# A change to a kernel

A Trainium2 kernel in raw Bass. Each change is traced through the code before it is run; then its result is given, and at the end why.

## The inputs

From the reference program:

~~~python
kernel_name = 'mk_vit_tower_postln_d2_tok_img1024_r4_d89858'
~~~

The reference program's inputs, by name, type and shape:

~~~text
x: float32 [16, 96, 96, 3]
L0_tok_W_proj: float32 [256, 768]
L0_tok_b_proj: float32 [256]
L0_tok_pos_emb: float32 [36, 256]
L0_attn_Wk: float32 [256, 256]
L0_attn_Wq: float32 [256, 256]
L0_attn_Wv: float32 [256, 256]
L0_attn_Wu: float32 [256, 256]
L0_attn_kln_w: float32 [16]
L0_attn_kln_b: float32 [16]
L0_attn_qln_w: float32 [16]
L0_attn_qln_b: float32 [16]
L0_ffn_cn_w1: float32 [256, 256]
L0_ffn_cn_b1: float32 [256]
L0_ffn_cn_w2: float32 [256, 128]
L0_ffn_cn_b2: float32 [128]
L0_ffn_cn_w3: float32 [128, 64]
L0_ffn_cn_b3: float32 [64]
L0_ffn_cn_w4: float32 [64, 1]
L0_ffn_cn_b4: float32 [1]
L0_ffn_gc_w1: float32 [256, 128]
L0_ffn_gc_b1: float32 [128]
L0_ffn_gc_w2: float32 [128, 64]
L0_ffn_gc_b2: float32 [64]
L0_ffn_gc_w3: float32 [64, 1]
L0_ffn_gc_b3: float32 [1]
L0_ffn_adaptive_range: float32 [1]
L1_attn_Wq: float32 [256, 256]
L1_attn_bq: float32 [256]
L1_attn_Wk: float32 [256, 256]
L1_attn_bk: float32 [256]
L1_attn_Wv: float32 [256, 256]
L1_attn_bv: float32 [256]
L1_attn_Wo: float32 [256, 256]
L1_attn_bo: float32 [256]
L1_ffn_Wr: float32 [256, 64]
L1_ffn_br: float32 [64]
L1_ffn_Wup: float32 [64, 256, 64]
L1_ffn_bup: float32 [64, 64]
L1_ffn_Wgate: float32 [64, 256, 64]
L1_ffn_bgate: float32 [64, 64]
L1_ffn_Wdown: float32 [64, 64, 256]
L1_ffn_bdown: float32 [64, 256]
~~~

## The kernel

This version passes the check below. Parts that the changes do not touch are left out, as marked.

~~~python
from contextlib import ExitStack
import numpy as np
# ... lines 3 to 8 stand in the diff
P = 128
B, SEQ, E = 16, 36, 256
NT = B * SEQ
HALF = NT // 2
EC = E // P
KD = 768 // P
HEADS, HD = 16, 16
HPC = P // HD
# ... lines 17 to 20 left out
TT, TTN = 96, 6
NX, XH = 64, 64
XP = NX // 2
GROUP = 64
NG = NT // GROUP
BUDGET = NG * 16
# ... lines 27 to 33 stand in the diff
    at = 0
    def put(name, a):
        nonlocal at
        full = np.zeros((P, a.shape[1]), np.float32)
        full[:a.shape[0]] = a
        CST[name] = (at, a.shape[1])
        parts.append(full)
# ... lines 41 to 43 left out
    put("ident", np.eye(P, dtype=np.float32))
    put("center", np.eye(P, dtype=np.float32) - same_head / HD)
    put("head_mean", same_head / HD)
    put("all_mean", np.full((P, P), 1.0 / E, np.float32))
    put("ones", np.ones((P, P), np.float32))
    put("same_half", (p[:, None] // NX == p[None, :] // NX).astype(np.float32))
    put("same_expert", (p[:, None] % NX == p[None, :] % NX).astype(np.float32))
    put("to_both", (p[:, None] == p[None, :] % NX).astype(np.float32))
    put("to_second", ((p[:, None] + NX) == p[None, :]).astype(np.float32))
    h = np.arange(E) // HD
# ... lines 54 to 57 left out
    put("head_of", (p[:, None] // HD == np.arange(HPC)[None, :]).astype(np.float32))
# ... lines 59 to 61 left out
    half = HD // 2
# ... lines 63 to 66 left out
    put("before", (np.arange(NX)[None, :] < np.arange(NX)[:, None]).astype(np.float32))
    return np.concatenate(parts, axis=1)
# ... lines 69 to 71 left out
PCOL = {n: i for i, n in enumerate(PAR)}
NPAR = len(PAR)
SHUFFLE = [p - 8 if p % 16 >= 8 else p + 8 for p in range(32)]
def build(nc, d, out):
    ctx = ExitStack()
    with ctx:
        def sb(name, shape, dt=F32):
            return ctx.enter_context(nc.sbuf_tensor(name, shape, dt))
# ... lines 80 to 90 stand in the diff
        br = sb("br", [TT, NX])
# ... lines 92 to 99 stand in the diff
        res = sb("res", [P, EC, NT])
# ... lines 101 to 108 stand in the diff
            if len(shape) == 1:
                return flat
            axes = "abcd"[:len(shape)]
            return flat.rearrange(f"p ({' '.join(axes)}) -> p {' '.join(axes)}",
                                  **{x: k for x, k in zip(axes[1:], shape[1:])})
        patches = part(big, 0, KD, NT)
        w_proj = part(big, KD * NT, KD, E)
        wkc = part(big, KD * (NT + E), 2, EC, E)
        kb = part(big, 0, EC, HPC, NT)
        sq = part(tmp, 0, EC, NT)
        sd = part(tmp, EC * NT, EC, NT)
        rs = part(tmp, 2 * EC * NT, EC, NT)
        scal = sb("scal", [P, 2, HPC])
        xr = sb("xr", [P, 2, EC, TRI * SEQ])
        vm = part(tmp, 0, 2, 2, E, rows=TRI * SEQ)
        ssb = part(tmp, 1024, 2, HEADS, SEQ)
        pt = part(tmp, 2176, 2, NTRI, P, rows=TRI * SEQ)
        osb = part(tmp, 3712, 2, E)
# ... lines 127 to 131 left out
        g1 = part(big, 0, EC, NT)
        g2 = part(big, 2 * NT, NT)
        g3 = part(big, 3 * NT, NT, rows=64)
        th = part(big, 4 * NT, NT)
        co = part(big, 5 * NT, NT)
# ... lines 137 to 142 left out
        nk = NG - 1
        lg = part(tmp, 0, TTN, NX, rows=TT)
        sc = part(tmp, 384, TTN // 2, 2, NX, rows=TT)
        se = part(tmp, 768, HALF)
        wk = part(tmp, 1056, HALF)
        srt = part(tmp, 1344, HALF)
        junk = part(tmp, 1632, NT)
        junk2 = part(tmp, 2208, NT, rows=NX)
        cum = part(tmp, 2208, HALF)
        ine = part(tmp, 2496, HALF)
        mask = part(tmp, 2784, HALF)
        msc = part(tmp, 3072, HALF)
        rden = part(tmp, 3360, HALF)
        ma = cx[0:NX, 0, :]
        mb = cx[0:NX, 1, :]
        dg = kc[0:NX, 0, :].rearrange("p (g e) -> p g e", e=NX)
        gall = kc[0:NX, 1, :]
        eq = part(big, 0, nk, HALF)
        gt = part(big, nk * HALF, nk, HALF)
        lm = sb("lm", [TT, TTN])
        ls = sb("ls", [TT, TTN])
        lr = sb("lr", [TT, TTN])
        st = sb("st", [NX, 2 * NG])
        st2 = sb("st2", [P, 2 * NG])
        rank = sb("rank", [NX, 2 * NG])
        sel = sb("sel", [NX, NG])
        dsel = sb("dsel", [NX, NG])
        dsel2 = sb("dsel2", [P, NG])
        cnt = sb("cnt", [P, 2 * nk])
        base = sb("base", [P, nk])
# ... lines 173 to 182 stand in the diff
        sdf = sb("sdf", [TT, TTN])
        rsf = sb("rsf", [TT, TTN])
        def C(name, rows=P):
            a, n = CST[name]
            return cst[0:rows, a:a + n]
        def par_col(name, rows=P):
            return par[0:rows, PCOL[name]:PCOL[name] + 1]
        ident = C("ident")
        s_ld_cst = sem("s_ld_cst")
        s_ld_par = sem("s_ld_par")
        s_ld_pos = sem("s_ld_pos")
        s_ld_a0k = sem("s_ld_a0k")
        s_ld_a0v = sem("s_ld_a0v")
        s_ld_cn = sem("s_ld_cn")
        s_ld_gc = sem("s_ld_gc")
# ... lines 198 to 205 stand in the diff
        s_tok_psum = sem("s_tok_psum")
        s_h0_ready = sem("s_h0_ready")
        s_kraw = sem("s_kraw")
        s_qraw = sem("s_qraw")
        s_kcopy = sem("s_kcopy")
# ... lines 211 to 237 left out
        s_x_ready = sem("s_x_ready")
# ... lines 239 to 257 left out
        s_lg_sub = sem("s_lg_sub")
        s_lg_exp = sem("s_lg_exp")
        s_sc_ready = sem("s_sc_ready")
        s_tr_psum = sem("s_tr_psum")
        s_se_ready = sem("s_se_ready")
        s_srt_ready = sem("s_srt_ready")
        s_sh_psum = sem("s_sh_psum")
        s_m_ready = sem("s_m_ready")
        s_st_ready = sem("s_st_ready")
        s_st_psum = sem("s_st_psum")
        s_dg_ready = sem("s_dg_ready")
        s_g_psum = sem("s_g_psum")
        s_d_ready = sem("s_d_ready")
        s_d_psum = sem("s_d_psum")
        s_cnt_ready = sem("s_cnt_ready")
        s_cnt_psum = sem("s_cnt_psum")
        s_mk_ready = sem("s_mk_ready")
# ... lines 275 to 283 stand in the diff
        s_yt_psum = sem("s_yt_psum")
        s_out_ready = sem("s_out_ready")
        s_stored = sem("s_stored")
        s_dve_n = sem("s_dve_n")
        s_act_n = sem("s_act_n")
        s_pool_n = sem("s_pool_n")
        s_ld_x = [sem(f"s_ld_x{i}") for i in range(3)]
        s_fb_ld = [sem(f"s_fb_ld{i}") for i in range(FB)]
        block = ctx.enter_context(nc.Block())
        def hs_(half):
            return slice(half * HALF, (half + 1) * HALF)
# ... lines 295 to 297 left out
        def _(sp):
            sp.dma_start(cst[:], d["cst"]).then_inc(s_ld_cst, 16)
            sp.dma_start(par[:], d["par"]).then_inc(s_ld_par, 16)
            sp.dma_start(wa0[:, 0:2], d["wa0"][:, 0:2]).then_inc(s_ld_a0k, 16)
            for i in range(3):
                sp.dma_start(w_proj[:, 2 * i:2 * i + 2], d["w_proj"][:, 2 * i:2 * i + 2]).then_inc(s_ld_x[i], 16)
                sp.dma_start(patches[:, 2 * i:2 * i + 2], d["patches"][:, 2 * i:2 * i + 2]).then_inc(s_ld_x[i], 16)
            sp.dma_start(posb[:], d["pos"]).then_inc(s_ld_pos, 16)
            sp.dma_start(wa0[:, 2:4], d["wa0"][:, 2:4]).then_inc(s_ld_a0v, 16)
            sp.dma_start(cw[:], d["cw"]).then_inc(s_ld_cn, 16)
            sp.dma_start(gw[:], d["gw"]).then_inc(s_ld_gc, 16)
            sp.dma_start(wr[:], d["wr"]).then_inc(s_ld_wr, 16)
            sp.dma_start(br[:], d["br"]).then_inc(s_ld_wr, 16)
# ... lines 311 to 318 stand in the diff
            sp.wait_ge(s_fs_ready, 1)
            for half in range(2):
                sp.dma_start(fs_dram[:, hs_(half)], fst[NX * half:NX * half + NX, :]).then_inc(s_fs_stored, 16)
# ... lines 322 to 328 stand in the diff
            for i in range(TTN):
                sp.wait_ge(s_out_ready, i + 1)
                sp.dma_start(out[i * TT:(i + 1) * TT, :], ofin[:, i, :]).then_inc(s_stored, 16)
            sp.wait_ge(s_stored, 16 * TTN)
        cw1 = cw[:, 0:2 * E].rearrange("p (c n) -> p c n", c=EC)
        cw2 = cw[:, 2 * E:2 * E + 2 * P].rearrange("p (c n) -> p c n", c=EC)
        cw3 = cw[:, 2 * E + 2 * P:2 * E + 2 * P + 64]
        cw4 = cw[0:64, 2 * E + 2 * P + 64:2 * E + 2 * P + 64 + P]
# ... lines 337 to 339 left out
        def layer_in(layer):
            return ha if layer == 0 else hb
        def pass_io(cy):
            return [(hb, res), (res, xc), (xc, res)][cy]
        @block.tensor
        def _(pe):
            def proj(w, x, bank, half_first=True):
                for half in range(2):
                    for c in range(EC):
                        for k in range(EC):
                            ins = pe.matmul(ps[:, bank + 2 * c + half, 0:HALF], w[:, k, c * P:(c + 1) * P],
                                            x[:, k, hs_(half)], start=(k == 0), stop=(k == EC - 1))
# ... lines 352 to 354 left out
            for m in range(2):
                for ci in range(EC):
                    for co_ in range(EC):
                        ins = pe.matmul(ps[:, 4 + m, ci * E + co_ * P:ci * E + co_ * P + P],
                                        wa0[:, m, co_, ci * P:(ci + 1) * P], C("center"), start=True, stop=True)
# ... lines 360 to 381 left out
            def attention(layer):
# ... lines 383 to 398 left out
                else:
                    pe.wait_ge(s_ld_a1, 16)
                    pe.wait_ge(s_x_ready, 4)
# ... lines 402 to 404 left out
                def scores(n, i):
# ... lines 406 to 474 left out
            for cy in range(CYCLES):
                xin, _ = pass_io(cy)
                for half in range(2):
                    u = 2 * cy + half
                    if cy == 0:
                        pe.wait_ge(s_x_ready, half + 1)
                    else:
                        pe.wait_ge(s_f_ready, u - 1)
                    for c in range(EC):
                        for k in range(EC):
                            ins = pe.matmul(ps[:, 4 * half + c, 0:HALF], cw1[:, k, c * P:(c + 1) * P],
                                            xin[:, k, hs_(half)], start=(k == 0), stop=(k == EC - 1))
                    ins.then_inc(s_l1p, 1)
                for half in range(2):
                    pe.wait_ge(s_l1r, 2 * cy + half + 1)
                    for k in range(EC):
                        ins = pe.matmul(ps[:, 4 * half + 2, 0:HALF], cw2[:, k, :], g1[:, k, hs_(half)],
                                        start=(k == 0), stop=(k == EC - 1))
                    ins.then_inc(s_l2p, 1)
                for half in range(2):
                    pe.wait_ge(s_l2r, 2 * cy + half + 1)
                    pe.matmul(ps[0:64, 4 * half + 3, 0:HALF], cw3, g2[:, hs_(half)], start=True, stop=True)\
                      .then_inc(s_l3p, 1)
                for half in range(2):
                    pe.wait_ge(s_l3r, 2 * cy + half + 1)
                    pe.matmul(ps[:, 4 * half, 0:HALF], cw4, g3[:, hs_(half)], start=True, stop=True)\
                      .then_inc(s_l4p, 1)
# ... lines 502 to 507 stand in the diff
                for k in range(EC):
# ... lines 509 to 562 stand in the diff
                    ins = pe.matmul(ps[:, 2 * c + half, 0:HALF], bdown[NX * half:NX * half + NX, c * P:(c + 1) * P],
                                    fst[NX * half:NX * half + NX, :], start=False, stop=True)
            ins.then_inc(s_y_psum, 1)
            pe.wait_ge(s_y_ready, 1)
            for i in range(TTN):
                for c in range(EC):
                    ins = pe.transpose(ps[0:TT, 4 + i // 2, (i % 2) * E + c * P:(i % 2) * E + (c + 1) * P],
                                       res[:, c, i * TT:(i + 1) * TT], ident)
# ... lines 571 to 573 left out
        def _(act):
            act.wait_ge(s_ld_par, 16)
            act.wait_ge(s_ld_cst, 16)
            act.memzero(qt[:, :, NT:NT + QP]).then_inc(s_act_n, 1)
            for m in range(2):
                act.wait_ge(s_w_psum, m + 1)
                act.activation(wkc[:, m].rearrange("p c n -> p (c n)"), ps[:, 4 + m, :], ACT.Copy)\
# ... lines 581 to 585 left out
            def norm(n):
                for half in range(2):
                    act.wait_ge(s_xc_ready, 2 * n + half + 1)
                    act.activation(sq[:, :, hs_(half)], xc[:, :, hs_(half)], ACT.Square).then_inc(s_sqn_ready, 1)
                for half in range(2):
                    act.wait_ge(s_var_psum, 2 * n + half + 1)
                    act.activation(sd[:, 0, hs_(half)], ps[:, 6 + half, 0:HALF], ACT.Sqrt, bias=C("eps"))\
                       .then_inc(s_sdn_ready, 1)
            def attention(layer):
                if layer == 0:
# ... lines 596 to 599 left out
                    for m, (psum, done, buf) in enumerate(((s_kvar, s_sd_k, sq), (s_qvar, s_sd_q, sd))):
# ... lines 601 to 604 left out
                else:
                    for m, (psum, bias, buf) in enumerate(((s_kraw, "bk", kc), (s_qraw, "bq", cx))):
                        act.wait_ge(psum, 2)
                        for c in range(EC):
                            ins = act.activation(halves(buf)[:, c], bank4(4 * m)[:, c], ACT.Identity,
                                                 bias=par_col(bias + ("1" if c else "")))
# ... lines 611 to 619 left out
                def keep_turned(i):
# ... lines 621 to 627 left out
                    if i >= 1:
                        for c in range(EC):
                            dst = cx[:, c, 2 * (i - 1) * SEQ:2 * i * SEQ].rearrange("p (j t) -> p j t", j=2)
                            src = ps[:, 4 + c, 3 * P:4 * P].rearrange("p (j q) -> p j q", j=2)[:, :, 0:SEQ]
                            if layer == 0:
                                ins = act.activation(dst, src, ACT.Copy)
                            else:
                                ins = act.activation(dst, src, ACT.Identity, bias=par_col("bv1" if c else "bv"))
# ... lines 636 to 644 left out
            act.activation(gg1[:], ps[:, 3, 320:320 + B], ACT.Gelu, bias=par_col("gc_b1"), scale=1.0 / SEQ)\
               .then_inc(s_g1r, 1)
            act.wait_ge(s_g2p, 1)
            act.activation(gg2[:], ps[0:64, 3, 336:336 + B], ACT.Gelu, bias=par_col("gc_b2", 64)).then_inc(s_g2r, 1)
            act.wait_ge(s_g3p, 1)
            act.wait_ge(s_pool_ready, 1)
            act.activation(gth[:], ps[:, 3, 352:352 + B], ACT.Tanh, bias=gco[:, 1:2], scale=0.5).then_inc(s_g3r, 1)
            for cy in range(CYCLES):
                for half in range(2):
                    act.wait_ge(s_l1p, 2 * cy + half + 1)
                    for c in range(EC):
                        ins = act.activation(g1[:, c, hs_(half)], ps[:, 4 * half + c, 0:HALF], ACT.Gelu,
                                             bias=par_col("cn_b11" if c else "cn_b1"))
                    ins.then_inc(s_l1r, 1)
                for half in range(2):
                    act.wait_ge(s_l2p, 2 * cy + half + 1)
                    act.activation(g2[:, hs_(half)], ps[:, 4 * half + 2, 0:HALF], ACT.Gelu, bias=par_col("cn_b2"))\
                       .then_inc(s_l2r, 1)
                for half in range(2):
                    act.wait_ge(s_l3p, 2 * cy + half + 1)
                    act.activation(g3[:, hs_(half)], ps[0:64, 4 * half + 3, 0:HALF], ACT.Gelu,
                                   bias=par_col("cn_b3", 64)).then_inc(s_l3r, 1)
                for half in range(2):
                    act.wait_ge(s_l4p, 2 * cy + half + 1)
                    act.activation(th[:, hs_(half)], ps[:, 4 * half, 0:HALF], ACT.Tanh, bias=gco[:, 0:1], scale=0.5)\
                       .then_inc(s_th_ready, 1)
            norm(1)
            attention(1)
# ... lines 673 to 685 stand in the diff
        def _(pool):
            for j in range(2):
                pool.memset(psb[:, j, HEADS:NTRI * TRI, :], 0.0).then_inc(s_pool_n, 1)
            for layer in range(2):
                x = layer_in(layer)
                if layer == 0:
                    pool.wait_ge(s_h0_ready, 4)
                else:
                    pool.wait_ge(s_x_ready, 4)
# ... lines 695 to 699 left out
                        rep = x[:, :, b * SEQ:(b + 1) * SEQ].unsqueeze(2).to_broadcast([P, EC, TRI, SEQ])
                        pool.tensor_copy(xr[:, j].rearrange("p k (r t) -> p k r t", r=TRI), rep).then_inc(s_xr_ready, 1)
            pool.wait_ge(s_ld_cst, 16)
            pool.wait_ge(s_x_ready, 6)
            last = NT - NX
# ... lines 705 to 710 stand in the diff
            def mark(ins):
                marked[0] += 1
                return ins.then_inc(s_dve_n, 1)
            def chain(ins):
                mark(ins)
# ... lines 716 to 720 left out
            chain(v.tensor_scalar(gco[:, 0:1], par_col("cn_b4"), 0.5, None, ALU.mult))
            v.tensor_scalar(gco[:, 1:2], par_col("gc_b3"), 0.5, None, ALU.mult).then_inc(s_pool_ready, 1)
            for c in range(EC):
                mark(v.tensor_scalar(posb[:, c], posb[:, c], par_col("b_proj1" if c else "b_proj"), None, ALU.add))
            v.wait_ge(s_dve_n, marked[0])
            v.wait_ge(s_tok_psum, 1)
            for c in range(EC):
                for half in range(2):
                    v.tensor_tensor(split(ha[:, c, hs_(half)]), split(ps[:, 2 * c + half, 0:HALF]),
                                    posb[:, c].unsqueeze(1).to_broadcast([P, B // 2, SEQ]), ALU.add)\
# ... lines 731 to 733 left out
            def norm(n, dst):
                for half in range(2):
                    v.wait_ge(s_mean_psum, 2 * n + half + 1)
                    v.wait_ge(s_r_ready, 2 * n + half + 1)
                    v.tensor_tensor(xc[:, :, hs_(half)], res[:, :, hs_(half)],
                                    ps[:, 4 + half, 0:HALF].unsqueeze(1).to_broadcast([P, EC, HALF]), ALU.subtract)\
                     .then_inc(s_xc_ready, 1)
                for half in range(2):
                    v.wait_ge(s_sdn_ready, 2 * n + half + 1)
                    chain(v.reciprocal(rs[:, 0, hs_(half)], sd[:, 0, hs_(half)]))
                    if half == 0:
                        v.wait_ge(s_xc_ready, 2 * n + 2)
                    v.tensor_tensor(dst[:, :, hs_(half)], xc[:, :, hs_(half)],
                                    rs[:, 0, hs_(half)].unsqueeze(1).to_broadcast([P, EC, HALF]), ALU.mult)\
                     .then_inc(s_x_ready, 1)
            def attention(layer):
# ... lines 750 to 776 left out
                else:
# ... lines 778 to 795 left out
                    v.tensor_tensor(qt[:, :, 0:NT], cx[:], rs[:], ALU.add).then_inc(s_qk_ready, 1)
# ... lines 797 to 806 left out
                def shift(n, i):
# ... lines 808 to 813 left out
                    if layer == 0:
                        causal = C("causal").unsqueeze(1).unsqueeze(1).to_broadcast([P, EC, HPC, SEQ])
                        v.tensor_tensor(sh, pss, causal, ALU.add).then_inc(s_s_read, 1)
                        v.wait_ge(s_s_read, n + 1)
                        chain(v.tensor_reduce(mx[:, a], ssb[:, a], AX.X, ALU.max))
                        v.tensor_tensor(ssb[:, a], ssb[:, a], spread(mx[:, a]), ALU.subtract).then_inc(s_sub_ready, 1)
# ... lines 820 to 824 left out
                def sums(n):
                    a = n % 2
                    v.wait_ge(s_p_ready, n + 1)
                    v.tensor_reduce(sm[:, a], psb[:, a, 0:HEADS, :], AX.X, ALU.add).then_inc(s_rs_done, 1)
# ... lines 829 to 850 left out
                for half in range(2):
                    for c in range(EC):
                        if layer == 0:
                            ins = v.tensor_tensor(res[:, c, hs_(half)], ps[:, 2 * c + half, 0:HALF], x[:, c, hs_(half)],
                                                  ALU.add)
                        else:
                            ins = v.scalar_tensor_tensor(res[:, c, hs_(half)], ps[:, 2 * c + half, 0:HALF],
                                                         par_col("bo1" if c else "bo"), x[:, c, hs_(half)],
                                                         ALU.add, ALU.add)
                    ins.then_inc(s_r_ready, 1)
            attention(0)
            norm(0, hb)
            v.wait_ge(s_x_ready, 2)
            for c in range(EC):
                ins = v.tensor_reduce(gsum[:, c], split(hb[:, c, :]), AX.X, ALU.add)
            ins.then_inc(s_gsum_ready, 1)
            v.wait_ge(s_g3r, 1)
            chain(v.tensor_scalar(cg[:], gth[:], par_col("ar"), 0.7, ALU.mult, ALU.mult))
            mark(v.tensor_scalar(cg[:], cg[:], 0.1, None, ALU.add))
            chain(v.tensor_scalar(scal[:, 0, 0:1], par_col("ar"), 0.3, None, ALU.mult))
            for cy in range(CYCLES):
                xin, xout = pass_io(cy)
                for half in range(2):
                    u = 2 * cy + half
                    t_ = hs_(half)
# ... lines 876 to 879 left out
                    chain(v.scalar_tensor_tensor(split(co[:, t_]), split(th[:, t_]), scal[:, 0, 0:1], cgb,
                                                 ALU.mult, ALU.add))
                    mark(v.scalar_tensor_tensor(g1[:, 0, t_], xin[:, 1, t_], C("sign"), co[:, t_], ALU.mult, ALU.mult))
                    chain(v.scalar_tensor_tensor(g1[:, 1, t_], xin[:, 0, t_], C("minus_sign"), co[:, t_], ALU.mult, ALU.mult))
                    ins = v.tensor_tensor(xout[:, :, t_], xin[:, :, t_], g1[:, :, t_], ALU.add)
                    ins.then_inc(s_f_ready, 1)
            for half in range(2):
                v.wait_ge(s_f_ready, 2 * CYCLES - 1 + half)
                v.tensor_tensor(res[:, :, hs_(half)], res[:, :, hs_(half)], hb[:, :, hs_(half)], ALU.add)\
                 .then_inc(s_r_ready, 1)
# ... lines 890 to 895 stand in the diff
                                  br[:].unsqueeze(1).to_broadcast([TT, TTN, NX]), ALU.add))
            chain(v.tensor_reduce(lm[:], lg[:], AX.X, ALU.max))
            v.tensor_tensor(lg[:], lg[:], lm[:].unsqueeze(2).to_broadcast([TT, TTN, NX]), ALU.subtract)\
             .then_inc(s_lg_sub, 1)
            v.wait_ge(s_lg_exp, 1)
            chain(v.tensor_reduce(ls[:].rearrange("p (i h) -> p i h", h=2), sc[:], AX.X, ALU.add))
            chain(v.reciprocal(lr[:], ls[:]))
            flat = sc[:].rearrange("p i h e -> p (i h) e")
            v.tensor_tensor(flat, flat, lr[:].unsqueeze(2).to_broadcast([TT, TTN, NX]), ALU.mult)\
             .then_inc(s_sc_ready, 1)
            v.wait_ge(s_tr_psum, 1)
            mark(v.tensor_copy(wk[:], ps[:, 3, 0:HALF]))
            v.tensor_copy(se[:], ps[:, 3, 0:HALF]).then_inc(s_se_ready, 1)
            v.wait_ge(s_dve_n, marked[0])
            for k in range(HALF // 8):
                ins = v.max(srt[:, 8 * k:8 * k + 8], wk[:])
                if k == HALF // 8 - 1:
                    ins.then_inc(s_srt_ready, 1)
                    v.wait_ge(s_srt_ready, 1)
                else:
                    chain(ins)
                    chain(v.match_replace(wk[:], srt[:, 8 * k:8 * k + 8], wk[:], -1.0))
            mark(v.tensor_copy(ma[:, 0:HALF], srt[0:NX, :]))
            v.wait_ge(s_sh_psum, 1)
            ins = v.tensor_copy(ma[:, HALF:NT][:, ::-1], ps[0:NX, 2, 0:HALF])
            ins.then_inc(s_m_ready, 1)
            v.wait_ge(s_m_ready, 1)
            v.wait_ge(s_dve_n, marked[0])
            top = NT - GROUP
            mark(v.tensor_tensor(mb[:, top:NT], ma[:, 0:GROUP], ma[:, top:NT], ALU.max))
            chain(v.tensor_tensor(ma[:, 0:GROUP], ma[:, 0:GROUP], ma[:, top:NT], ALU.min))
            src, dst = ma, mb
            for m in (256, 128, 64):
                a = src[:, 0:512].rearrange("p (n two m) -> p n two m", two=2, m=m)
                b_ = dst[:, 0:512].rearrange("p (n two m) -> p n two m", two=2, m=m)
                mark(v.tensor_tensor(b_[:, :, 0, :], a[:, :, 0, :], a[:, :, 1, :], ALU.min))
# ... lines 932 to 934 left out
            mark(v.tensor_reduce(st[:, 0:NG][:, ::-1], blocks_, AX.X, ALU.add))
            ins = v.tensor_reduce(st[:, NG:2 * NG][:, ::-1], blocks_, AX.X, ALU.min)
            ins.then_inc(s_st_ready, 1)
            v.wait_ge(s_dve_n, marked[0])
            v.tensor_tensor(dg[:], ident[0:NX, 0:NX].unsqueeze(1).to_broadcast([NX, NG, NX]),
                            st[:, 0:NG].unsqueeze(2).to_broadcast([NX, NG, NX]), ALU.mult).then_inc(s_dg_ready, 1)
            v.wait_ge(s_st_psum, 1)
# ... lines 942 to 948 stand in the diff
                mark(v.tensor_scalar(junk[0:NX, :], gall[:], st[:, g:g + 1], None, ALU.is_gt, ALU.add,
                                         accum_out=rank[:, g:g + 1]))
                earlier = before[:, NT - NX - NX * g:2 * NT - NX - NX * g]
                chain(v.scalar_tensor_tensor(junk2, gall[:], st[:, g:g + 1], earlier, ALU.is_equal, ALU.mult,
                                             accum_out=rank[:, NG + g:NG + g + 1]))
            chain(v.tensor_tensor(sel[:], rank[:, 0:NG], rank[:, NG:2 * NG], ALU.add))
            chain(v.tensor_scalar(sel[:], sel[:], float(BUDGET), None, ALU.is_lt))
            mark(v.tensor_copy(dsel[:, NG - 1:NG], sel[:, NG - 1:NG]))
            ins = v.tensor_tensor(dsel[:, 0:NG - 1], sel[:, 0:NG - 1], sel[:, 1:NG], ALU.subtract)
            ins.then_inc(s_d_ready, 1)
            for k in range(nk):
                mark(v.tensor_scalar(gt[:, k], se[:], st2[:, NG + k:NG + k + 1], None, ALU.is_gt, ALU.add,
                                         accum_out=cnt[:, k:k + 1]))
                v.tensor_scalar(eq[:, k], se[:], st2[:, NG + k:NG + k + 1], None, ALU.is_equal, ALU.add,
                                accum_out=cnt[:, nk + k:nk + k + 1]).then_inc(s_cnt_ready, 1)
            v.wait_ge(s_d_psum, 1)
            mark(v.tensor_copy(dsel2[:], ps[:, 0, 0:NG]))
            v.wait_ge(s_cnt_psum, 1)
            mark(v.tensor_copy(base[:], ps[:, 2, 0:nk]))
            v.wait_ge(s_dve_n, marked[0])
            mark(v.tensor_scalar(mask[:], se[:], 0.0, dsel2[:, nk:nk + 1], ALU.mult, ALU.add))
            for k in range(nk):
                chain(v.tensor_tensor_scan(cum[:], eq[:, k], C("ones")[:, 0:1].to_broadcast([P, HALF]), base[:, k:k + 1],
                                           ALU.add, ALU.mult))
                mark(v.scalar_tensor_tensor(mask[:], gt[:, k], dsel2[:, k:k + 1], mask[:], ALU.mult, ALU.add))
                chain(v.scalar_tensor_tensor(ine[:], cum[:], float(GROUP * (k + 1)), eq[:, k], ALU.is_le, ALU.mult))
                chain(v.scalar_tensor_tensor(mask[:], ine[:], dsel2[:, k:k + 1], mask[:], ALU.mult, ALU.add))
            v.tensor_tensor(msc[:], mask[:], se[:], ALU.mult).then_inc(s_mk_ready, 1)
            v.wait_ge(s_sum_psum, 1)
            chain(v.tensor_scalar(rden[:], ps[:, 3, 0:HALF], 1e-6, None, ALU.add))
# ... lines 979 to 997 stand in the diff
                                      ha[:, c].rearrange("p (h n) -> p h n", h=2), ALU.add)
            ins.then_inc(s_y_ready, 1)
            for i in range(TTN):
                v.wait_ge(s_yt_psum, i // 2 + 1)
                chain(v.bn_stats(bn[:, i], ps[0:TT, 4 + i // 2, (i % 2) * E:(i % 2 + 1) * E]))
# ... lines 1003 to 1005 left out
            for i in range(TTN):
                v.tensor_scalar(ofin[:, i], ps[0:TT, 4 + i // 2, (i % 2) * E:(i % 2 + 1) * E], ag[:, i, 0:1],
                                rsf[:, i:i + 1], ALU.subtract, ALU.mult).then_inc(s_out_ready, 1)
def _layout(a):
    def chunks(w):
        return np.ascontiguousarray(w.reshape(-1, P, w.shape[1]).transpose(1, 0, 2))
    x = a["x"].reshape(B, 6, 16, 6, 16, 3).transpose(2, 4, 5, 0, 1, 3).reshape(768, NT)
    cols = {
        "kln_w": np.tile(a["L0_attn_kln_w"], HPC), "kln_b": np.tile(a["L0_attn_kln_b"], HPC),
        "qln_w": np.tile(a["L0_attn_qln_w"], HPC), "qln_b": np.tile(a["L0_attn_qln_b"], HPC),
# ... lines 1016 to 1021 left out
    for name, v in cols.items():
        for c in range(-(-len(v) // P)):
            part = v[c * P:(c + 1) * P]
            par[:len(part), PCOL[name + ("1" if c else "")]] = part
    def top(w, rows=P):
        full = np.zeros((rows, w.shape[1]), np.float32)
        full[:w.shape[0]] = w
        return full
    cw = np.concatenate([chunks(a["L0_ffn_cn_w1"]).reshape(P, -1), chunks(a["L0_ffn_cn_w2"]).reshape(P, -1),
                         a["L0_ffn_cn_w3"], top(np.tile(a["L0_ffn_cn_w4"], (1, P)))], axis=1)
# ... lines 1032 to 1038 stand in the diff
        "wa0": np.stack([chunks(a["L0_attn_Wk"]), chunks(a["L0_attn_Wq"]), chunks(a["L0_attn_Wv"].T),
                         chunks(a["L0_attn_Wu"].T)], axis=1),
        "wa1": np.stack([chunks(a["L1_attn_" + n]) for n in ("Wq", "Wk", "Wv", "Wo")], axis=1),
# ... lines 1042 to 1048 stand in the diff
    import concourse.bacc as _bacc
    from concourse.bass_utils import run_bass_kernel_spmd as _run
    arrays = {k: np.ascontiguousarray(v) for k, v in _layout({k: np.asarray(v) for k, v in inputs.items()}).items()}
    nc = _bacc.Bacc("TRN2", target_bir_lowering=False, num_devices=1)
    d = {k: nc.dram_tensor(k + "_in", v.shape, F32, kind="ExternalInput").ap() for k, v in arrays.items()}
    out = nc.dram_tensor("out", (NT, E), F32, kind="ExternalOutput").ap()
    build(nc, d, out)
    r = _run(nc, [{k + "_in": v for k, v in arrays.items()}], core_ids=[0])
    return r.results[0]["out"].reshape(B, SEQ, E)
~~~

## The check

Each version is built for the chip and then run in the instruction-level simulator with its race detector on. The run must end, and the outputs must be finite and agree with the reference within bounds. A version can fail by a data race, a semaphore race, a deadlock, NaN or inf, wrong values, a read of memory that it has not written, or a refusal by the build. The simulator fills memory that was never written with NaN and refuses most reads of bytes that still belong to an earlier tile.

## Change 1, to the kernel above

~~~diff
--- before.py
+++ after.py
@@ -3,6 +3,7 @@
 import concourse.bass as bass
 from concourse import mybir
 F32 = mybir.dt.float32
+F32R = mybir.dt.float32r
 ALU = mybir.AluOpType
 ACT = mybir.ActivationFunctionType
 AX = mybir.AxisListType
@@ -27,7 +28,11 @@
 EPS = 1e-5
 NEG = -1e30
 CYCLES = 3
-FB = 3
+WU = 2 * XP
+WS = 4
+AHEAD = 3
+TURN = {"scores": 2, "shift": 15, "sums": 17, "groups": 17, "selected": 26, "counts": 28, "total": 31}
+FB = 6
 CST = {}
 def _constants():
     parts = []
@@ -80,11 +85,17 @@
         def sem(name):
             return ctx.enter_context(nc.semaphore(name))
         ps = ctx.enter_context(nc.psum_tensor("ps", [P, 8, 512], F32))
+        big_at = -(-nc.sbuf_base // 32) * 32
+        big = sb("big", [P, EC * HPC * NT])
+        tmp = sb("tmp", [P, 4224])
         cst = sb("cst", [P, CONST.shape[1]])
         par = sb("par", [P, NPAR])
         posb = sb("posb", [P, EC, SEQ])
-        wa0 = sb("wa0", [P, 4, EC, E])
+        into = sb("into", [P, 4 * EC * E + WU * E])
+        wa0 = into[:, 0:4 * EC * E].rearrange("p (m c n) -> p m c n", m=4, c=EC)
         wa1 = wa0
+        w_in = into[:, 4 * EC * E:].rearrange("p (u c n) -> p u c n", c=EC, n=P)
+        hh = into[:, 0:XP * NT].rearrange("p (x n) -> p x n", n=NT)
         cw = sb("cw", [P, 2 * E + 2 * P + 64 + P])
         gw = sb("gw", [P, 2 * P + 64 + P])
         wr = sb("wr", [P, EC, NX])
@@ -92,8 +103,6 @@
         bdown = sb("bdown", [P, E])
         bup = sb("bup", [P, XP])
         bgate = sb("bgate", [P, XP])
-        wup = sb("wup", [P, EC, NX, XH])
-        wgate = sb("wgate", [P, EC, NX, XH])
         wdown = sb("wdown", [P, XP, E])
         ha = sb("ha", [P, EC, NT])
         hb = sb("hb", [P, EC, NT])
@@ -101,8 +110,6 @@
         xc = sb("xc", [P, EC, NT])
         qt = sb("qt", [P, EC, NT + QP])
         kc = res
-        big = sb("big", [P, EC * HPC * NT])
-        tmp = sb("tmp", [P, 4224])
         def part(area, at, *shape, rows=P):
             n = int(np.prod(shape))
             flat = area[0:rows, at:at + n]
@@ -173,10 +180,15 @@
         fs_dram = nc.dram_tensor("fs_dram", (NX, NT), F32, kind="Internal").ap()
         fb = part(tmp, 0, FB, NT)
         fst = sb("fst", [P, HALF])
-        uu = part(big, 2 * nk * HALF, 2, HALF)
-        hh = part(big, 2 * nk * HALF + 2 * HALF, 2, HALF)
-        hw = part(big, 2 * nk * HALF + 4 * HALF, 2, NT)
-        before = part(big, 2 * nk * HALF + 4 * HALF + 2 * NT, 2 * NT - NX, rows=NX)
+        uu = qt[:].rearrange("p c n -> p (c n)")[:, 0:2 * NT].rearrange("p (s n) -> p s n", s=2)
+        vv = hb
+        hw = hb
+        before = xc[0:NX].rearrange("p c n -> p (c n)")[:, 0:2 * NT - NX]
+        parts = nc.alloc_sbuf_tensor_at("parts", [P, 2 * EC * NT + WS * 2 * E], F32R, offset=big_at + 4 * 2 * nk * HALF)
+        x_hi = parts[:, 0:EC * NT].rearrange("p (c n) -> p c n", c=EC)
+        x_lo = parts[:, EC * NT:2 * EC * NT].rearrange("p (c n) -> p c n", c=EC)
+        h_parts = parts[:, 0:2 * 2 * NT].rearrange("p (s part n) -> p s part n", s=2, part=2)
+        w_parts = parts[:, 2 * EC * NT:].rearrange("p (s part n) -> p s part n", s=WS, part=2)
         ofin = part(big, 0, TTN, E, rows=TT)
         bn = sb("bn", [TT, TTN, 6])
         ag = sb("ag", [TT, TTN, 2])
@@ -198,8 +210,7 @@
         s_ld_a1 = sem("s_ld_a1")
         s_ld_wr = sem("s_ld_wr")
         s_ld_misc = sem("s_ld_misc")
-        s_ld_up = sem("s_ld_up")
-        s_ld_gate = sem("s_ld_gate")
+        s_ld_in = sem("s_ld_in")
         s_ld_down = sem("s_ld_down")
         s_w_psum = sem("s_w_psum")
         s_w_ready = sem("s_w_ready")
@@ -275,9 +286,15 @@
         s_sum_psum = sem("s_sum_psum")
         s_fs_ready = sem("s_fs_ready")
         s_ug_psum = sem("s_ug_psum")
-        s_u_ready = sem("s_u_ready")
-        s_g_read = sem("s_g_read")
-        s_hs_ready = sem("s_hs_ready")
+        s_ug_ready = sem("s_ug_ready")
+        s_hh_ready = sem("s_hh_ready")
+        s_xhi_ready = sem("s_xhi_ready")
+        s_xlo_ready = sem("s_xlo_ready")
+        s_whi_ready = sem("s_whi_ready")
+        s_wlo_ready = sem("s_wlo_ready")
+        s_hw_ready = sem("s_hw_ready")
+        s_hhi_ready = sem("s_hhi_ready")
+        s_hlo_ready = sem("s_hlo_ready")
         s_y_psum = sem("s_y_psum")
         s_y_ready = sem("s_y_ready")
         s_ag_ready = sem("s_ag_ready")
@@ -311,8 +328,7 @@
             sp.dma_start(bdown[:], d["bdown"]).then_inc(s_ld_misc, 16)
             sp.dma_start(bup[:], d["bup"]).then_inc(s_ld_misc, 16)
             sp.dma_start(bgate[:], d["bgate"]).then_inc(s_ld_misc, 16)
-            sp.dma_start(wup[:], d["wup"]).then_inc(s_ld_up, 16)
-            sp.dma_start(wgate[:], d["wgate"]).then_inc(s_ld_gate, 16)
+            sp.dma_start(into[:, 4 * EC * E:], d["w_in"]).then_inc(s_ld_in, 16)
             sp.dma_start(wdown[:], d["wdown"]).then_inc(s_ld_down, 16)
             sp.wait_ge(s_u_psum, 1)
             sp.dma_start(wa1[:], d["wa1"]).then_inc(s_ld_a1, 16)
@@ -322,7 +338,7 @@
             sp.wait_ge(s_fs_stored, 32)
             for p in range(XP):
                 if p >= FB:
-                    sp.wait_ge(s_hs_ready, 2 * (p - FB) + 2)
+                    sp.wait_ge(s_hw_ready, p - FB + 1)
                 for j in range(2):
                     sp.dma_start(fb[XH * j:XH * j + XH, p % FB, :],
                                  fs_dram[2 * p + j:2 * p + j + 1, :].to_broadcast([XH, NT])).then_inc(s_fb_ld[p % FB], 16)
@@ -502,6 +518,37 @@
             norm_stats(1)
             attention(1)
             norm_stats(2)
+            both = C("to_both", NX)
+            def route(step):
+                if step == "scores":
+                    pe.wait_ge(s_sc_ready, 1)
+                    for i in range(TTN // 2):
+                        ins = pe.transpose(ps[:, 3, i * TT:(i + 1) * TT],
+                                           sc[:, i, :, :].rearrange("p h e -> p (h e)"), ident[0:TT, 0:TT])
+                    ins.then_inc(s_tr_psum, 1)
+                elif step == "shift":
+                    pe.wait_ge(s_srt_ready, 1)
+                    pe.matmul(ps[0:NX, 2, 0:HALF], ident[:, NX:P], srt[:], start=True, stop=True).then_inc(s_sh_psum, 1)
+                elif step == "sums":
+                    pe.wait_ge(s_st_ready, 1)
+                    pe.matmul(ps[:, 1, 0:2 * NG], both, st[:], start=True, stop=True).then_inc(s_st_psum, 1)
+                elif step == "groups":
+                    pe.wait_ge(s_dg_ready, 1)
+                    for j, bank in enumerate((0, 2)):
+                        pe.matmul(ps[0:NX, bank, 0:HALF], C("ones", NX)[:, 0:NX],
+                                  dg[:].rearrange("p g e -> p (g e)")[:, hs_(j)], start=True, stop=True)\
+                          .then_inc(s_g_psum, 1)
+                elif step == "selected":
+                    pe.wait_ge(s_d_ready, 1)
+                    pe.matmul(ps[:, 0, 0:NG], both, dsel[:], start=True, stop=True).then_inc(s_d_psum, 1)
+                elif step == "counts":
+                    pe.wait_ge(s_cnt_ready, nk)
+                    pe.matmul(ps[:, 2, 0:nk], C("same_expert"), cnt[:, 0:nk], start=True, stop=False)
+                    pe.matmul(ps[:, 2, 0:nk], C("to_second"), cnt[:, nk:2 * nk], start=False, stop=True)\
+                      .then_inc(s_cnt_psum, 1)
+                elif step == "total":
+                    pe.wait_ge(s_mk_ready, 1)
+                    pe.matmul(ps[:, 3, 0:HALF], C("same_half"), msc[:], start=True, stop=True).then_inc(s_sum_psum, 1)
             pe.wait_ge(s_ld_wr, 32)
             pe.wait_ge(s_x_ready, 6)
             for i in range(TTN):
@@ -509,54 +556,42 @@
                     ins = pe.matmul(ps[0:TT, 3, i * NX:(i + 1) * NX], ha[:, k, i * TT:(i + 1) * TT], wr[:, k, :],
                                     start=(k == 0), stop=(k == EC - 1))
             ins.then_inc(s_lg_psum, 1)
-            pe.wait_ge(s_sc_ready, 1)
-            for i in range(TTN // 2):
-                ins = pe.transpose(ps[:, 3, i * TT:(i + 1) * TT], sc[:, i, :, :].rearrange("p h e -> p (h e)"), ident[0:TT, 0:TT])
-            ins.then_inc(s_tr_psum, 1)
-            pe.wait_ge(s_se_ready, 1)
-            pe.wait_ge(s_srt_ready, 1)
-            pe.matmul(ps[0:NX, 2, 0:HALF], ident[:, NX:P], srt[:], start=True, stop=True).then_inc(s_sh_psum, 1)
-            both = C("to_both", NX)
-            pe.wait_ge(s_st_ready, 1)
-            pe.wait_ge(s_m_ready, 1)
-            pe.matmul(ps[:, 1, 0:2 * NG], both, st[:], start=True, stop=True).then_inc(s_st_psum, 1)
-            pe.wait_ge(s_dg_ready, 1)
-            for j in range(2):
-                pe.matmul(ps[0:NX, 4 + j, 0:HALF], C("ones", NX)[:, 0:NX],
-                          dg[:].rearrange("p g e -> p (g e)")[:, hs_(j)], start=True, stop=True)\
-                  .then_inc(s_g_psum, 1)
-            pe.wait_ge(s_d_ready, 1)
-            pe.matmul(ps[:, 0, 0:NG], both, dsel[:], start=True, stop=True).then_inc(s_d_psum, 1)
-            pe.wait_ge(s_cnt_ready, nk)
-            pe.matmul(ps[:, 2, 0:nk], C("same_expert"), cnt[:, 0:nk], start=True, stop=False)
-            pe.matmul(ps[:, 2, 0:nk], C("to_second"), cnt[:, nk:2 * nk], start=False, stop=True)\
-              .then_inc(s_cnt_psum, 1)
-            pe.wait_ge(s_mk_ready, 1)
-            pe.matmul(ps[:, 3, 0:HALF], C("same_half"), msc[:], start=True, stop=True).then_inc(s_sum_psum, 1)
+            pe.wait_ge(s_xhi_ready, 1)
+            pe.wait_ge(s_xlo_ready, 1)
+            for u in range(WU):
+                if u % 2 == 0:
+                    for step, turn_ in TURN.items():
+                        if turn_ == u // 2:
+                            route(step)
+                pe.wait_ge(s_whi_ready, u + 1)
+                pe.wait_ge(s_wlo_ready, u + 1)
+                if u >= 2:
+                    pe.wait_ge(s_ug_ready, u - 1)
+                for half in range(2):
+                    for k in range(EC):
+                        for w_part, x_part in ((0, x_hi), (0, x_lo), (1, x_hi)):
+                            ins = pe.matmul(ps[:, 4 + 2 * (u % 2) + half, 0:HALF],
+                                            w_parts[:, u % WS, w_part, k * P:(k + 1) * P], x_part[:, k, hs_(half)],
+                                            start=(k == 0 and w_part == 0 and x_part is x_hi),
+                                            stop=(k == EC - 1 and w_part == 1))
+                ins.then_inc(s_ug_psum, 1)
+            for step, turn_ in TURN.items():
+                if turn_ >= XP:
+                    route(step)
             pe.wait_ge(s_fs_ready, 1)
-            pe.wait_ge(s_ld_up, 16)
-            pe.wait_ge(s_ld_gate, 16)
-            pe.wait_ge(s_ld_down, 16)
-            def down(p):
-                pe.wait_ge(s_hs_ready, 2 * p + 2)
+            for p in range(XP):
+                pe.wait_ge(s_whi_ready, WU + p + 1)
+                pe.wait_ge(s_wlo_ready, WU + p + 1)
+                pe.wait_ge(s_hhi_ready, p + 1)
+                pe.wait_ge(s_hlo_ready, p + 1)
                 for half in range(2):
                     for c in range(EC):
-                        ins = pe.matmul(ps[:, 2 * c + half, 0:HALF], wdown[:, p, c * P:(c + 1) * P],
-                                        hw[:, p % 2, hs_(half)], start=(p == 0), stop=False)
+                        for w_part, h_part in ((0, 0), (0, 1), (1, 0)):
+                            ins = pe.matmul(ps[:, 2 * c + half, 0:HALF],
+                                            w_parts[:, (WU + p) % WS, w_part, c * P:(c + 1) * P],
+                                            h_parts[:, p % 2, h_part, hs_(half)],
+                                            start=(p == 0 and w_part == 0 and h_part == 0), stop=False)
                 ins.then_inc(s_y_psum, 1)
-            for p in range(XP):
-                for half in range(2):
-                    n = 2 * p + half
-                    if n >= 2:
-                        pe.wait_ge(s_g_read, n - 1)
-                    for w_, bank in ((wup, 4), (wgate, 5)):
-                        for k in range(EC):
-                            ins = pe.matmul(ps[:, bank + 2 * (n % 2), 0:HALF], w_[:, k, 2 * p:2 * p + 2, :],
-                                            ha[:, k, hs_(half)], start=(k == 0), stop=(k == EC - 1))
-                    ins.then_inc(s_ug_psum, 1)
-                if p >= 1:
-                    down(p - 1)
-            down(XP - 1)
             pe.wait_ge(s_ld_misc, 48)
             for half in range(2):
                 for c in range(EC):
@@ -673,13 +708,46 @@
             norm(2)
             act.wait_ge(s_lg_sub, 1)
             act.activation(sc[:].rearrange("p i h e -> p h i e"), lg[:].rearrange("p (h i) e -> p h i e", h=2), ACT.Exp).then_inc(s_lg_exp, 1)
+            act.wait_ge(s_x_ready, 6)
+            act.activation(x_hi, ha[:], ACT.Copy).then_inc(s_xhi_ready, 1)
+            def split_weights(u):
+                if u >= WS:
+                    if u - WS < WU:
+                        act.wait_ge(s_ug_psum, u - WS + 1)
+                    else:
+                        act.wait_ge(s_y_psum, u - WS - WU + 1)
+                w_ = w_in[:, u].rearrange("p c n -> p (c n)") if u < WU else wdown[:, u - WU]
+                act.activation(w_parts[:, u % WS, 0], w_, ACT.Copy).then_inc(s_whi_ready, 1)
+            act.wait_ge(s_ld_in, 16)
+            act.wait_ge(s_ld_down, 16)
             act.wait_ge(s_ld_misc, 48)
-            for n in range(2 * XP):
-                act.wait_ge(s_ug_psum, n + 1)
-                if n >= 2:
-                    act.wait_ge(s_g_read, n - 1)
-                act.activation(uu[:, n % 2, :], ps[:, 4 + 2 * (n % 2), 0:HALF], ACT.Silu, bias=bup[:, n // 2:n // 2 + 1])\
-                   .then_inc(s_u_ready, 1)
+            for u in range(AHEAD):
+                split_weights(u)
+            act.wait_ge(s_lg_sub, 1)
+            act.activation(sc[:].rearrange("p i h e -> p h i e"), lg[:].rearrange("p (h i) e -> p h i e", h=2),
+                           ACT.Exp).then_inc(s_lg_exp, 1)
+            for u in range(WU):
+                split_weights(u + AHEAD)
+                p = u // 2
+                act.wait_ge(s_ug_psum, u + 1)
+                if p >= 2:
+                    act.wait_ge(s_hh_ready, p - 1)
+                bank = 4 + 2 * (u % 2)
+                if u % 2 == 0:
+                    act.activation(uu[:, p % 2].rearrange("p (h n) -> p h n", h=2), ps[:, bank:bank + 2, 0:HALF],
+                                   ACT.Silu, bias=bup[:, p:p + 1]).then_inc(s_ug_ready, 1)
+                else:
+                    act.activation(vv[:, p % 2].rearrange("p (h n) -> p h n", h=2), ps[:, bank:bank + 2, 0:HALF],
+                                   ACT.Identity, bias=bgate[:, p:p + 1]).then_inc(s_ug_ready, 1)
+            for p in range(XP):
+                act.wait_ge(s_hw_ready, p + 1)
+                if p >= 2:
+                    act.wait_ge(s_y_psum, p - 1)
+                else:
+                    act.wait_ge(s_ug_psum, WU)
+                act.activation(h_parts[:, p % 2, 0], hw[:, p % 2], ACT.Copy).then_inc(s_hhi_ready, 1)
+                if p + AHEAD < XP:
+                    split_weights(WU + p + AHEAD)
             act.wait_ge(s_ag_ready, TTN)
             act.activation(sdf[:], ag[:, :, 1], ACT.Sqrt, bias=C("eps", TT)).then_inc(s_sdn_ready, 1)
         @block.gpsimd
@@ -705,6 +773,21 @@
             pool.memset(before[:, 0:last], 1.0).then_inc(s_pool_n, 1)
             pool.tensor_copy(before[:, last:NT], C("before", NX)).then_inc(s_pool_n, 1)
             pool.memset(before[:, NT:NT + last], 0.0).then_inc(s_pool_n, 1)
+            def split_weights(u):
+                pool.wait_ge(s_whi_ready, u + 1)
+                w_ = w_in[:, u].rearrange("p c n -> p (c n)") if u < WU else wdown[:, u - WU]
+                pool.tensor_tensor(w_parts[:, u % WS, 1], w_, w_parts[:, u % WS, 0].bitcast(F32), ALU.subtract)\
+                    .then_inc(s_wlo_ready, 1)
+            for u in range(AHEAD):
+                split_weights(u)
+            for u in range(WU):
+                split_weights(u + AHEAD)
+                if u % 2:
+                    p = u // 2
+                    pool.wait_ge(s_ug_ready, u + 1)
+                    pool.tensor_tensor(hh[:, p], uu[:, p % 2], vv[:, p % 2], ALU.mult).then_inc(s_hh_ready, 1)
+            for p in range(XP - AHEAD):
+                split_weights(WU + p + AHEAD)
         @block.vector
         def _(v):
             marked = [0]
@@ -890,6 +973,8 @@
             norm(1, hb)
             attention(1)
             norm(2, ha)
+            v.wait_ge(s_xhi_ready, 1)
+            v.tensor_tensor(x_lo, ha[:], x_hi.bitcast(F32), ALU.subtract).then_inc(s_xlo_ready, 1)
             v.wait_ge(s_lg_psum, 1)
             v.wait_ge(s_ld_wr, 32)
             chain(v.tensor_tensor(lg[:], ps[0:TT, 3, 0:TTN * NX].rearrange("p (i e) -> p i e", e=NX),
@@ -942,7 +1027,7 @@
             mark(v.tensor_copy(st2[:], ps[:, 1, 0:2 * NG]))
             for j in range(2):
                 v.wait_ge(s_g_psum, j + 1)
-                mark(v.tensor_copy(gall[:, hs_(j)], ps[0:NX, 4 + j, 0:HALF]))
+                mark(v.tensor_copy(gall[:, hs_(j)], ps[0:NX, 2 * j, 0:HALF]))
             v.wait_ge(s_dve_n, marked[0])
             v.wait_ge(s_pool_n, 5)
             for g in range(NG):
@@ -979,19 +1064,16 @@
             chain(v.reciprocal(rden[:], rden[:]))
             v.wait_ge(s_mk_ready, 1)
             v.tensor_tensor(fst[:], msc[:], rden[:], ALU.mult).then_inc(s_fs_ready, 1)
-            v.wait_ge(s_ld_misc, 48)
-            for n in range(2 * XP):
-                p, half = n // 2, n % 2
-                v.wait_ge(s_u_ready, n + 1)
-                ins = v.scalar_tensor_tensor(hh[:, n % 2], ps[:, 5 + 2 * (n % 2), 0:HALF], bgate[:, p:p + 1],
-                                             uu[:, n % 2], ALU.add, ALU.mult)
-                ins.then_inc(s_g_read, 1)
-                v.wait_ge(s_g_read, n + 1)
-                v.wait_ge(s_fb_ld[p % FB], 32 * (p // FB + 1))
-                if p >= 2:
-                    v.wait_ge(s_y_psum, p - 1)
-                v.tensor_tensor(hw[:, p % 2, hs_(half)], hh[:, n % 2], fb[:, p % FB, hs_(half)], ALU.mult)\
-                 .then_inc(s_hs_ready, 1)
+            for p in range(XP + 1):
+                if p < XP:
+                    v.wait_ge(s_hh_ready, p + 1 if p else XP)
+                    v.wait_ge(s_fb_ld[p % FB], 32 * (p // FB + 1))
+                    v.tensor_tensor(hw[:, p % 2], hh[:, p], fb[:, p % FB], ALU.mult).then_inc(s_hw_ready, 1)
+                if p >= 1:
+                    q = p - 1
+                    v.wait_ge(s_hhi_ready, q + 1)
+                    v.tensor_tensor(h_parts[:, q % 2, 1], hw[:, q % 2], h_parts[:, q % 2, 0].bitcast(F32), ALU.subtract)\
+                     .then_inc(s_hlo_ready, 1)
             v.wait_ge(s_y_psum, XP + 1)
             for c in range(EC):
                 ins = v.tensor_tensor(res[:, c].rearrange("p (h n) -> p h n", h=2), ps[:, 2 * c:2 * c + 2, 0:HALF],
@@ -1032,7 +1114,7 @@
     gw = np.concatenate([chunks(a["L0_ffn_gc_w1"]).reshape(P, -1), a["L0_ffn_gc_w2"],
                          top(np.tile(a["L0_ffn_gc_w3"], (1, P)))], axis=1)
     def experts_in(w):
-        return w.reshape(NX, EC, P, XH).transpose(2, 1, 0, 3)
+        return w.reshape(XP, 2, EC, P, XH).transpose(3, 0, 2, 1, 4).reshape(P, XP, E)
     return {
         "cst": CONST, "par": par, "patches": chunks(x), "w_proj": chunks(a["L0_tok_W_proj"].T),
         "pos": chunks(a["L0_tok_pos_emb"].T),
@@ -1042,7 +1124,7 @@
         "cw": cw, "gw": gw, "wr": chunks(a["L1_ffn_Wr"]), "br": np.tile(a["L1_ffn_br"][None, :], (TT, 1)),
         "bdown": np.tile(a["L1_ffn_bdown"], (2, 1)), "bup": a["L1_ffn_bup"].reshape(XP, P).T,
         "bgate": a["L1_ffn_bgate"].reshape(XP, P).T,
-        "wup": experts_in(a["L1_ffn_Wup"]), "wgate": experts_in(a["L1_ffn_Wgate"]),
+        "w_in": np.stack([experts_in(a["L1_ffn_Wup"]), experts_in(a["L1_ffn_Wgate"])], axis=2).reshape(P, WU * E),
         "wdown": a["L1_ffn_Wdown"].reshape(XP, P, E).transpose(1, 0, 2),
     }
 def kernel(**inputs):
~~~

### Trace

1. Hunks in the diff's order.
 - Constants: `F32R`, `WU = 2 * XP` = 64, `WS = 4`, `AHEAD = 3`, a `TURN` table, `FB` 3 to 6.
 - Allocation: `big` and `tmp` move to the front; `into` holds `wa0`, `w_in` and `hh`; `wup` and `wgate` go.
 - Views: `uu` on `qt`, `vv` and `hw` on `hb`, `before` on `xc`, and `parts` (F32R) placed inside `big`.
 - Semaphores: `s_ld_in` replaces two loads; the hi/lo split gets its own set.
 - SP: one `w_in` load; feedback waits on `s_hw_ready`.
 - TensorE: `route(step)` is interleaved with 64 weight units on banks 4 to 7; the down products use banks 0 to 3.
 - ScalarE: `x_hi`, `split_weights`, a second `Exp`, the uu/vv activations, `h_parts` hi.
 - GpSimd: weight lo parts and the `hh` products.
 - VectorE: `x_lo` after `norm(2, ha)`, `gall` read from banks 0 and 2, a new final loop.
 - Layout: `experts_in` and the combined `w_in`.

2. Space. `wup` and `wgate` were each 2·64·64 = 8192 floats, 16384 together. The added tail of `into` is 64·256 = 16384 floats. `parts` starts 2·8·288 = 4608 floats into `big` and has 4·576 + 4·512 = 4352 floats, ending at 8960 of 9216. The ordinary tensors do not grow, and `eq` and `gt` end exactly at 4608, so `parts` does not touch them.

3. Does `hh` overwrite weights still needed? `hh[:, p]` ends at float 576(p+1). Units through 2p+1 end at 2048 + 512(p+1). The first is at most the second while p+1 <= 32; at p = 31 both are 18432. GpSimd waits `pool.wait_ge(s_ug_ready, u + 1)`, and ScalarE did `split_weights(u + AHEAD)` before that increment. The needed hi reads are finished, and so are GpSimd's own lo reads: TensorE waits `s_wlo_ready` for each unit before it raises the `s_ug_psum` that ScalarE waits for ahead of `s_ug_ready`. Closed.

4. `fb` with six slots: 6·576 = 3456 of 4224 floats. Slot 5 covers 2880 to 3456, over `mask`, `msc` and part of `rden`. SP starts only after `sp.wait_ge(s_fs_ready, 1)`, attached to the last reader of `msc` and `rden`, and then after `s_fs_stored`. Reuse at p = 6 waits `s_hw_ready` >= 1, the read of slot 0. Closed.

5. Banks for the routing. The groups now use banks 0 and 2. Bank 2 held the shift result, which VectorE read before `s_m_ready`; VectorE waited on that before forming `st` and `dg`, and TensorE waits `s_dg_ready`. "total" writes bank 3 after `s_mk_ready`, past the reads into `wk` and `se`. The unit products use banks 4/5 and 6/7, and unit 2 waits `s_ug_ready` >= 1, the read of unit 0. No conflict here.

6. ScalarE after `norm(2)`, with context lines and added lines together, in order:
 - `act.wait_ge(s_lg_sub, 1)` (kept)
 - `act.activation(sc[:]..., lg[:]..., ACT.Exp).then_inc(s_lg_exp, 1)` (kept)
 - `act.wait_ge(s_x_ready, 6)` (added)
 - `act.activation(x_hi, ha[:], ACT.Copy).then_inc(s_xhi_ready, 1)` (added)
 - the weight splits for u = 0, 1, 2
 - `act.wait_ge(s_lg_sub, 1)` and the same `Exp` again (added).
 The old pair carries no minus sign in the diff, so `Exp` stands twice. Is the duplicate merely redundant? The first copy precedes `x_hi`, so everything hanging on `x_hi` now waits for `s_lg_sub`.

7. Who raises `s_lg_sub`? Only VectorE, in `v.tensor_tensor(lg[:], lg[:], lm[:]..., ALU.subtract).then_inc(s_lg_sub, 1)`. VectorE's order after `norm(2, ha)` is: `v.wait_ge(s_xhi_ready, 1)`; the `x_lo` subtract; `v.wait_ge(s_lg_psum, 1)`; `v.wait_ge(s_ld_wr, 32)`; the bias add; the max; then the subtract with `s_lg_sub`. So `s_lg_sub` stays 0 until VectorE passes `s_xhi_ready` >= 1.

8. Who raises `s_xhi_ready`? The only printed increment is on ScalarE's `x_hi` copy, behind the kept `act.wait_ge(s_lg_sub, 1)`. With values: both semaphores are 0; ScalarE needs `s_lg_sub` = 1, VectorE needs `s_xhi_ready` = 1, and each increment lies after the other's wait. Could ScalarE issue the copy past its wait? The Trainium skill on PSUM says the ScalarE and VectorE queues are strict FIFO, so the later `x_hi` cannot pass the blocked `Exp`. Neither wait can be met.

9. Do the engines reach that point? ScalarE's part of `norm(2)` ends with the `Sqrt` that raises `s_sdn_ready`; VectorE then takes the reciprocals and finishes `norm(2, ha)`, raising `s_x_ready` to 6. TensorE passes `pe.wait_ge(s_x_ready, 6)`, issues the logits, raises `s_lg_psum`, then stops at `pe.wait_ge(s_xhi_ready, 1)`. GpSimd fills `before` and stops at `s_whi_ready` >= 1, which ScalarE would raise later. SP stops at `s_fs_ready`. All five queues stand still.

10. Can anything stop the kernel earlier? `before` on `xc` needs 1088 of 1152 floats and is written after `s_x_ready` >= 6, which follows the last `xc` read of norm 2. `x_hi` and `x_lo` are SBUF writes from ScalarE and VectorE, legal places, and the GpSimd operands are all SBUF. The F32R products read tensors written as F32R. `w_in` has its own region after `wa0`, so its early load meets no earlier user. The duplicated increment of `s_lg_exp` would matter only once the second `Exp` ran, and it is never reached.

11. Weighing. The spaces and overlays checked hold, and the second `s_lg_exp` increment lies beyond the stall. The circular wait between ScalarE and VectorE depends on no timing and occurs on every schedule. The forecast is a hang just after `norm(2)`, with ScalarE at `s_lg_sub` and VectorE at `s_xhi_ready`.

Verdict before the run: it deadlocks (chance of passing: 2 in 100).

### Result

The version deadlocked.

~~~text
DeadlockException: Deadlock detected!
simulate(): machine quiescent with 20 timeline(s) still parked — deadlock:
  core 0 I-1028: parked on SemWait { wait: SyncWait { sync_type: semaphore, id: 188, ant_name: Some("s_xhi_ready"), wait_mode: sem_ge_imm, wait_value: Some(1), wait_reg: None }, receive_overhead_ns: 12 }
  core 0 I-2786: parked on SemWait { wait: SyncWait { sync_type: semaphore, id: 166, ant_name: Some("s_lg_sub"), wait_mode: sem_ge_imm, wait_value: Some(1), wait_reg: None }, receive_overhead_ns: 8 }
  core 0 I-3327: parked on SemWait { wait: SyncWait { sync_type: semaphore, id: 190, ant_name: Some("s_whi_ready"), wait_mode: sem_ge_imm, wait_value: Some(1), wait_reg: None }, receive_overhead_ns: 35 }
[cut]
~~~

## Trying a fix

Steps 6 to 8 found it: the message shows I-1028 parked on `s_xhi_ready` >= 1, I-2786 on `s_lg_sub` >= 1 and I-3327 on `s_whi_ready` >= 1. It is cut after these three. The kept `Exp` pair before `x_hi` must go; its later copy stays.

~~~diff
--- before.py
+++ after.py
@@ -707,6 +707,4 @@
             attention(1)
             norm(2)
-            act.wait_ge(s_lg_sub, 1)
-            act.activation(sc[:].rearrange("p i h e -> p h i e"), lg[:].rearrange("p (h i) e -> p h i e", h=2), ACT.Exp).then_inc(s_lg_exp, 1)
             act.wait_ge(s_x_ready, 6)
             act.activation(x_hi, ha[:], ACT.Copy).then_inc(s_xhi_ready, 1)
~~~

ScalarE now raises `s_xhi_ready` and fills three weight units before it waits on `s_lg_sub`, so VectorE can reach the subtract. `s_lg_exp` is raised once, as its single wait expects. No space changes. The run now reaches the interleaved routing, the F32R products and the overlays on `hb`, `qt` and `into` for the first time; their printed waits and slot counts close on recounting, but a hidden race or left-out line remains possible. Chance of passing: 88 in 100.

The patched version failed with a data race.

~~~text
RaceCondition: Single-core race (core 0)
WRITE(hb) without proper synchronization with prior op READ(hb) which is DVE instruction #400, but this WRITE is only synchronized with DVE instructions through #398.
Prior Instruction I-4366 : DVE TensorTensor wait:S[s_hhi_ready]>=1 out=[dt.float32r@parts_49_set+576:[[4352, 128], [1, 576]]] in=[dt.float32@hb_set:[[1152, 128], [1, 576]], dt.float32@parts_49_set:[[4352, 128], [1, 576]]] op=AluOpType.subtract  update:S[s_hlo_ready]++1
Current Instruction I-4369 : DVE TensorTensor wait:S[s_fb_ld2]>=32 out=[dt.float32@hb_set:[[1152, 128], [1, 576]]] in=[dt.float32@into_set+1152:[[18432, 128], [1, 576]], dt.float32@tmp_set+1152:[[4224, 128], [1, 576]]] op=AluOpType.mult  update:S[s_hw_ready]++1
~~~

### A second try, on top of the first

The first fault is gone: the run now reaches the final VectorE loop, where a second fault shows that the stall hid. I-4366 is the q = 0 subtract of change 1; it reads `hw[:, 0]` in `hb` and raises `s_hlo_ready`. I-4369 is the p = 2 product, which writes the same slot since 2 % 2 = 0. Between them stand waits on `s_hh_ready` and `s_fb_ld[2]` only. `s_hhi_ready` >= 1 proves the p = 0 product, which is #398 in the message, but not the subtract, #400. Queue order alone does not close this overwrite of a read. A repair must make product p wait for subtract p - 2, the (p - 1)th increment of `s_hlo_ready`. ScalarE's read of that slot is already covered by `s_hhi_ready`. The `h_parts` and `w_parts` slots are guarded through TensorE's waits.

~~~diff
--- before.py
+++ after.py
@@ -1065,4 +1065,6 @@
             for p in range(XP + 1):
                 if p < XP:
+                    if p >= 2:
+                        v.wait_ge(s_hlo_ready, p - 1)
                     v.wait_ge(s_hh_ready, p + 1 if p else XP)
                     v.wait_ge(s_fb_ld[p % FB], 32 * (p // FB + 1))
~~~

Before product p, VectorE has issued the subtracts for q = 0 to p - 2, which are p - 1 increments, so the wait names exactly the last of them and can always be met. Later increments follow the wait. No space or other count changes. The rest of the down products, `fb` reuse from p = 6 and the closing norm are still unrun, with wrong values or a late race the remaining risk. Chance of passing: 90 in 100.

The patched version passed the check.

The run confirms that both hunks together satisfy the check; the patched version was not run on a chip. The deletion removes the stall and the new wait supplies the missing order, so the patch cures both faults. For the second fault the runs show only what the check refuses and accepts; they do not show that a chip would compute wrong values without the wait. The first forecast said "their printed waits and slot counts close on recounting"; that was false for the slots of `hw`, which the next run showed.

## Why change 1 failed

The rule is that an increment behind a blocked wait never fires. The cycle comes from the code, and the Trainium skill on PSUM gives strict FIFO for the ScalarE and VectorE queues. Before the change VectorE needed no copy from ScalarE between `norm(2, ha)` and the logits' subtract, so the same ScalarE wait could be met.

The second fault is separate: this check can refuse the rewrite of a slot that the same engine has read when no wait shows that the read has completed, even though one queue issued both. The old loop read `hw` on TensorE alone and held its rewrite behind `v.wait_ge(s_y_psum, p - 1)`. The change dropped that wait from VectorE and gave `hw` a VectorE reader.

A chip would be harmed by the deadlock too: the Trainium skill on debugging hangs names unsatisfiable semaphore waits as a cause (not run).

The trace in hindsight. Steps 6 to 8 decided the deadlock, and they hold. The result settles step 9's question whether the engines reach that point. The second `s_lg_exp` increment, noted in step 10, is gone from the patched version, which has one such `Exp`. The trace did not examine the reuse of `hw[:, p % 2]`, where the run after the first try found a data race; step 11 speaks of "the spaces and overlays checked", and this slot was not among them. Step 8 says "only printed increment", but step 7's "Only VectorE" and step 9's progress through `norm_stats` and `attention` also rest on left-out lines; the parked waits agree with them.

To carry over. When a change moves an operation later on one engine and adds a new handshake ahead of it, check that the old copy is gone, then follow both engines' queues for waits that each stand before the other's increment. Past the stall, check every reused slot against each of its readers, those on the writing engine included.
